# Splitting the first two adjacency chunks during the item-feature prologue, and an earlier schedule for the layernorm, transpose and extra-matmul stages of each block

A Trainium2 kernel in raw Bass, reviewed for correctness before it was run.

## The reference

~~~python
import numpy as np
import jax
import jax.numpy as jnp
def _softmax(x, axis=-1):
    return jax.nn.softmax(x, axis=axis)
def _gelu(x):
    return jax.nn.gelu(x, approximate=True)
def _silu(x):
    return jax.nn.silu(x)
def _sigmoid(x):
    return jax.nn.sigmoid(x)
def _layernorm(x, axis=-1, eps=1e-05):
    m = jnp.mean(x, axis=axis, keepdims=True)
    v = jnp.var(x, axis=axis, keepdims=True)
    return (x - m) / jnp.sqrt(v + eps)
def _scatter_add(tgt, idx, src, axis=0):
    return tgt.at[idx].add(src)
def _segment_sum(src, seg, n):
    return jax.ops.segment_sum(src, seg, n)
kernel_name = 'mk_adj_preln_d1_adj_r2_c908dc'
def setup_inputs(seed: int=0):
    np.random.seed(seed)
    _w = jnp.asarray
    def _rec_inputs():
        import jax
        import jax.numpy as jnp
        _gk = jax.random.key(seed)
        x = -8.776e-05 + 1 * jax.random.normal(jax.random.fold_in(_gk, 1), (10000, 128), jnp.float32)
        _a = jax.random.bernoulli(jax.random.fold_in(_gk, 2), 0.0002, (10000, 10000))
        _a = jnp.logical_or(_a, jnp.eye(10000, dtype=bool))
        _af = _a.astype(jnp.float32)
        _af = _af * jax.random.uniform(jax.random.fold_in(_gk, 3), (10000, 10000), jnp.float32, 0.05, 1)
        adj = _af
        return (x, adj)
    x, adj = _rec_inputs()
    def _L0_gnn_setup():
        import jax, jax.numpy as jnp
        import numpy as np
        N_USER = 10000
        N_ITEM = 10000
        HID = 128
        key = jax.random.key(seed)
        k1, k2, k3, k4, k5, k6, k7 = jax.random.split(key, 7)
        scale = 1.0 / np.sqrt(HID)
        return {'user_feat': jax.random.normal(k1, (N_USER, HID), dtype=jnp.float32), 'item_feat': jax.random.normal(k2, (N_ITEM, HID), dtype=jnp.float32), 'adj': jax.random.uniform(k3, (N_USER, N_ITEM), dtype=jnp.float32), 'W_item': jax.random.uniform(k4, (HID, HID), dtype=jnp.float32, minval=-scale, maxval=scale), 'b_item': jax.random.uniform(k5, (HID,), dtype=jnp.float32, minval=-scale, maxval=scale), 'W_user': jax.random.uniform(k6, (HID, HID), dtype=jnp.float32, minval=-scale, maxval=scale), 'b_user': jax.random.uniform(k7, (HID,), dtype=jnp.float32, minval=-scale, maxval=scale)}
    _L0_gnn_all = _L0_gnn_setup()
    _L0_gnn_in = {k: v for k, v in _L0_gnn_all.items() if k in ('item_feat', 'W_item', 'b_item', 'W_user', 'b_user')}
    del _L0_gnn_all
    return {'x': x, 'adj': adj, 'L0_gnn_item_feat': _L0_gnn_in['item_feat'], 'L0_gnn_W_item': _L0_gnn_in['W_item'], 'L0_gnn_b_item': _L0_gnn_in['b_item'], 'L0_gnn_W_user': _L0_gnn_in['W_user'], 'L0_gnn_b_user': _L0_gnn_in['b_user']}
def reference(x, adj, L0_gnn_item_feat, L0_gnn_W_item, L0_gnn_b_item, L0_gnn_W_user, L0_gnn_b_user):
    import jax
    import jax.numpy as jnp
    def _L0_gnn_ref(user_feat, item_feat, adj, W_item, b_item, W_user, b_user):
        import jax, jax.numpy as jnp
        import numpy as np
        N_USER = 10000
        N_ITEM = 10000
        HID = 128
        h = item_feat @ W_item.T + b_item
        b = user_feat @ W_user.T + b_user
        return jax.nn.relu(adj @ h + b)
    h = jnp.maximum(_layernorm(x, axis=-1), 0.0)
    x = x + _L0_gnn_ref(h, L0_gnn_item_feat, adj, L0_gnn_W_item, L0_gnn_b_item, L0_gnn_W_user, L0_gnn_b_user)
    return x
_drawn_inputs = setup_inputs
def setup_inputs(seed=0):
    import zlib
    import numpy as np
    out = dict(_drawn_inputs(seed))
    spreads = {}
    factors = {}
    for name, (base, spread) in spreads.items():
        noise = np.random.default_rng([zlib.crc32(name.encode()), seed]).standard_normal(out[name].shape)
        drawn = base * np.exp(spread * noise) if base else spread * noise
        out[name] = jnp.asarray(drawn.astype(out[name].dtype))
    for name, factor in factors.items():
        out[name] = (out[name] * factor).astype(out[name].dtype)
    return out
~~~

## The kernel before

This version passed the check below.

~~~python
import concourse.bass as bass
from concourse import mybir
from contextlib import ExitStack
USERS, ITEMS, HID = 10000, 10000, 128
P = 128
BLOCKS = 20
UB = USERS // BLOCKS
XT = 4
UT = UB // XT
TILES = ITEMS // P
REST = ITEMS - TILES * P
CHUNKS = 20
CT = -(-TILES // CHUNKS)
CUT = [CT] * (CHUNKS - 1) + [TILES - CT * (CHUNKS - 1)]
LAST_CUT = CUT[:-2] + [2, 2, 1, 1]
ROW = 2112
HG = 6
GROUPS = TILES // HG
BANK_TILES = HG // 2
BIAS_HI, BIAS_LO = 0, 32
EPS = 1e-5
RAW_SLOTS, HI_SLOTS, LO_SLOTS, FEAT_SLOTS = 5, 4, 2, 5
RAW_USES = CHUNKS // RAW_SLOTS
REST_HI_HI, REST_LO_HI, REST_HI_LO = 0, 32, 64
CHUNK_BEHIND_GROUP = {4: 0, 7: 1, 10: 2}
RELU_AFTER, SUM_AFTER, STATS_AFTER, MOMENTS_AFTER, STD_AFTER, SCALE_AFTER, NORM_AFTER = 4, 5, 6, 7, 9, 10, 12
REST_AFTER = 3
TRANSPOSE_BEFORE, EVACUATE_AFTER, EXTRA_BEFORE = 13, 15, 18
STORE_BEFORE = 9
def gnn_kernel(nc, adjt, adjt_rest, featt, xt, w_item_t, w_user_t, b_item, b_user, out):
    fp32, fp32r = mybir.dt.float32, mybir.dt.float32r
    ALU, ACT = mybir.AluOpType, mybir.ActivationFunctionType
    ctx = ExitStack()
    with ctx:
        def sb(name, shape, dt=fp32):
            return ctx.enter_context(nc.sbuf_tensor(name, shape, dt))
        def pb(name, shape):
            return ctx.enter_context(nc.psum_tensor(name, shape, fp32))
        def sem(name):
            return ctx.enter_context(nc.semaphore(name))
        adj_raw = sb("adj_raw", [P, RAW_SLOTS, CT * UB])
        adj_hi = sb("adj_hi", [P, HI_SLOTS, CT * UB], fp32r)
        adj_lo = sb("adj_lo", [P, LO_SLOTS, CT * UB], fp32r)
        rest_raw = sb("rest_raw", [P, 2, UB])
        rest_split = sb("rest_split", [P, UB], fp32r)
        h_hi = sb("h_hi", [P, TILES, HID], fp32r)
        h_lo = sb("h_lo", [P, TILES, HID], fp32r)
        h_rest = sb("h_rest", [P, HID])
        h_rest_split = sb("h_rest_split", [P, HID], fp32r)
        feat = sb("feat", [P, FEAT_SLOTS, HG * P])
        feat_rest = sb("feat_rest", [P, REST])
        w_item = sb("w_item", [P, HID])
        w_user = sb("w_user", [P, HID])
        w_user_hi = sb("w_user_hi", [P, HID], fp32r)
        w_user_lo = sb("w_user_lo", [P, HID], fp32r)
        ones = sb("ones", [P, P], fp32r)
        bias_item = sb("bias_item", [1, BANK_TILES * HID])
        bias_split = sb("bias_split", [P, BANK_TILES * HID], fp32r)
        bias_user = sb("bias_user", [P, 1])
        identity = sb("identity", [P, P])
        eps = sb("eps", [P, 1])
        x = sb("x", [P, 2, XT * HID])
        stats = sb("stats", [P, XT, 6])
        mean_var = sb("mean_var", [P, XT, 2])
        std = sb("std", [P, XT])
        rstd = sb("rstd", [P, XT])
        neg_mean_rstd = sb("neg_mean_rstd", [P, XT])
        norm = sb("norm", [P, XT * HID])
        norm_t_hi = sb("norm_t_hi", [P, UB], fp32r)
        norm_t_lo = sb("norm_t_lo", [P, UB], fp32r)
        result = sb("result", [P, 2, UB])
        acc = [pb(f"acc{i}", [P, 512]) for i in range(2)]
        ph = [pb(f"ph{i}", [P, 2, 512]) for i in range(2)]
        px = pb("px", [P, 512])
        pn = pb("pn", [P, 512])
        adj_in = [sem(f"adj_in{s}") for s in range(RAW_SLOTS)]
        rest_in = [sem(f"rest_in{s}") for s in range(2)]
        x_in = [sem(f"x_in{s}") for s in range(2)]
        feat_in = [sem(f"feat_in{s}") for s in range(FEAT_SLOTS)]
        bias_in = sem("bias_in")
        weights_in = sem("weights_in")
        later_weights_in = sem("later_weights_in")
        bias_zeroed = sem("bias_zeroed")
        zeroed = sem("zeroed")
        identity_ready = sem("identity_ready")
        hi_ready = sem("hi_ready")
        lo_ready = sem("lo_ready")
        chunk_used = sem("chunk_used")
        bias_hi_ready = sem("bias_hi_ready")
        bias_lo_ready = sem("bias_lo_ready")
        h_product = sem("h_product")
        h_hi_ready = sem("h_hi_ready")
        h_lo_ready = sem("h_lo_ready")
        rest_product = sem("rest_product")
        h_rest_ready = sem("h_rest_ready")
        h_rest_hi_ready = sem("h_rest_hi_ready")
        h_rest_lo_ready = sem("h_rest_lo_ready")
        w_user_hi_ready = sem("w_user_hi_ready")
        w_user_lo_ready = sem("w_user_lo_ready")
        tile_stats = sem("tile_stats")
        moments_ready = sem("moments_ready")
        std_ready = sem("std_ready")
        rstd_ready = sem("rstd_ready")
        scales_ready = sem("scales_ready")
        norm_ready = sem("norm_ready")
        x_transposed = sem("x_transposed")
        norm_transposed = sem("norm_transposed")
        norm_t_hi_ready = sem("norm_t_hi_ready")
        norm_t_lo_ready = sem("norm_t_lo_ready")
        rest_hi_ready = sem("rest_hi_ready")
        rest_lo_ready = sem("rest_lo_ready")
        relu_ready = sem("relu_ready")
        result_ready = sem("result_ready")
        stored = sem("stored")
        def uses(b, parity):
            return b * 8 + (16 if parity == 0 else 8)
        def blocks(eng, body):
            body(0, 0, CUT)
            body(1, 1, CUT)
            with eng.Fori(1, BLOCKS // 2 - 1) as pair:
                body(pair * 2, 0, CUT)
                body(pair * 2 + 1, 1, CUT)
            body(BLOCKS - 2, 0, CUT)
            body(BLOCKS - 1, 1, LAST_CUT)
        def known(b, value):
            return isinstance(b, int) and b == value
        def of_group(h, g):
            return h[:, g * HG:(g + 1) * HG, :].rearrange("p (i t) n -> p i (t n)", i=2)
        block = ctx.enter_context(nc.Block())
        @block.sync
        def _(sp):
            def load_group(g):
                if g >= FEAT_SLOTS:
                    sp.wait_ge(h_product, g - FEAT_SLOTS + 1)
                sp.dma_start(feat[:, g % FEAT_SLOTS, :],
                             featt[:, g * HG * P:(g + 1) * HG * P]).then_inc(feat_in[g % FEAT_SLOTS], 16)
            def load_chunk(b, c, cut):
                k, width = sum(cut[:c]), cut[c] * UB
                sp.dma_start(adj_raw[:, c % RAW_SLOTS, 0:width],
                             adjt[b, k // CT, :, k % CT * UB:k % CT * UB + width]).then_inc(adj_in[c % RAW_SLOTS], 16)
            def one_block(b, parity, cut):
                first, second = known(b, 0), known(b, 1)
                for c, n in enumerate(cut):
                    if not first or c >= RAW_SLOTS:
                        sp.wait_ge(lo_ready, b * CHUNKS + (c - RAW_SLOTS + 1))
                    if not first or c not in CHUNK_BEHIND_GROUP.values():
                        load_chunk(b, c, cut)
                    if c == 1:
                        if not first and not second:
                            sp.wait_ge(chunk_used, b * CHUNKS - CHUNKS)
                        sp.dma_start(x[:, parity, :], xt[b, :, :]).then_inc(x_in[parity], 16)
                        sp.dma_start(rest_raw[0:REST, parity, :], adjt_rest[b, :, :]).then_inc(rest_in[parity], 16)
                    if c == STORE_BEFORE and not first:
                        sp.wait_ge(result_ready, b)
                        sp.dma_start(out[b - 1, :, :], result[:, 1 - parity, :]).then_inc(stored, 16)
            sp.dma_start(bias_item[:, :], b_item).then_inc(bias_in, 16)
            sp.dma_start(w_item[:, :], w_item_t).then_inc(weights_in, 16)
            for g in range(GROUPS):
                load_group(g)
                if g in CHUNK_BEHIND_GROUP:
                    load_chunk(0, CHUNK_BEHIND_GROUP[g], CUT)
            sp.dma_start(feat_rest[:, :], featt[:, TILES * P:ITEMS]).then_inc(later_weights_in, 16)
            sp.dma_start(w_user[:, :], w_user_t).then_inc(later_weights_in, 16)
            sp.dma_start(bias_user[:, :], b_user).then_inc(later_weights_in, 16)
            blocks(sp, one_block)
            sp.wait_ge(result_ready, BLOCKS)
            sp.dma_start(out[BLOCKS - 1, :, :], result[:, 1, :]).then_inc(stored, 16)
            sp.wait_ge(stored, 16 * BLOCKS)
        @block.gpsimd
        def _(pool):
            nc.gpsimd.memset(bias_split[:, :].bitcast(fp32), 0.0)
            nc.gpsimd.memset(ones[:, :].bitcast(fp32), 1.0).then_inc(bias_zeroed, 1)
            nc.gpsimd.memset(h_rest_split[:, :].bitcast(fp32), 0.0)
            nc.gpsimd.memset(rest_split[:, :].bitcast(fp32), 0.0)
            nc.gpsimd.memset(eps[:, :], EPS).then_inc(zeroed, 1)
            nc.gpsimd.memset(identity[:, :], 0.0).then_inc(identity_ready, 1)
            pool.wait_ge(identity_ready, 1)
            nc.gpsimd.affine_select(out=identity[:, :], in_=identity[:, :], compare_op=ALU.not_equal, fill=1.0,
                                    base=0, pattern=[[-1, P]], channel_multiplier=1).then_inc(identity_ready, 1)
        @block.scalar
        def _(act):
            def one_block(b, parity, cut):
                first, second = known(b, 0), known(b, 1)
                for c, n in enumerate(cut):
                    width = n * UB
                    act.wait_ge(adj_in[c % RAW_SLOTS], b * (16 * RAW_USES) + 16 * (c // RAW_SLOTS + 1))
                    if not first or c >= HI_SLOTS:
                        act.wait_ge(chunk_used, b * CHUNKS + (c - HI_SLOTS + 1))
                    nc.scalar.activation(adj_hi[:, c % HI_SLOTS, 0:width], adj_raw[:, c % RAW_SLOTS, 0:width],
                                         ACT.Copy).then_inc(hi_ready, 1)
                    if c == RELU_AFTER and not first:
                        finish(b - 1, 1 - parity, b * CHUNKS)
                    if c == REST_AFTER:
                        if first:
                            act.wait_ge(h_rest_ready, 1)
                            act.wait_ge(zeroed, 1)
                            for at in (REST_HI_HI, REST_HI_LO):
                                done = nc.scalar.activation(h_rest_split[at:at + REST, :], h_rest[0:REST, :], ACT.Copy)
                            done.then_inc(h_rest_hi_ready, 1)
                            act.wait_ge(later_weights_in, 16 * 3)
                            nc.scalar.activation(w_user_hi[:, :], w_user[:, :], ACT.Copy).then_inc(w_user_hi_ready, 1)
                        act.wait_ge(rest_in[parity], uses(b, parity))
                        if not first:
                            act.wait_ge(chunk_used, b * CHUNKS)
                        for at in (REST_HI_HI, REST_LO_HI):
                            done = nc.scalar.activation(rest_split[at:at + REST, :], rest_raw[0:REST, parity, :], ACT.Copy)
                        done.then_inc(rest_hi_ready, 1)
                    if c == STD_AFTER:
                        act.wait_ge(moments_ready, b + 1)
                        nc.scalar.activation(std[0:UT, :], mean_var[0:UT, :, 1], ACT.Sqrt,
                                             bias=eps[0:UT, :]).then_inc(std_ready, 1)
                    if c == NORM_AFTER:
                        act.wait_ge(scales_ready, b + 1)
                        if not first:
                            act.wait_ge(norm_transposed, b)
                        for t in range(XT):
                            done = nc.scalar.activation(norm[0:UT, t * HID:(t + 1) * HID],
                                                        x[0:UT, parity, t * HID:(t + 1) * HID], ACT.Relu,
                                                        bias=neg_mean_rstd[0:UT, t:t + 1],
                                                        scale=rstd[0:UT, t:t + 1])
                        done.then_inc(norm_ready, 1)
                    if c == EVACUATE_AFTER:
                        act.wait_ge(norm_transposed, b + 1)
                        if not first:
                            act.wait_ge(chunk_used, b * CHUNKS)
                        nc.scalar.activation(norm_t_hi[:, :], pn[:, 0:UB], ACT.Copy).then_inc(norm_t_hi_ready, 1)
            def finish(b, parity, chunks):
                act.wait_ge(chunk_used, chunks)
                if not known(b, 0):
                    act.wait_ge(stored, b * 16)
                nc.scalar.activation(result[:, parity, :], acc[parity][:, 0:UB], ACT.Relu,
                                     bias=bias_user[:, :]).then_inc(relu_ready, 1)
            act.wait_ge(bias_in, 16)
            act.wait_ge(bias_zeroed, 1)
            nc.scalar.activation(bias_split[BIAS_HI:BIAS_HI + 1, :], bias_item[:, :], ACT.Copy).then_inc(bias_hi_ready, 1)
            for g in range(GROUPS):
                act.wait_ge(h_product, g + 1)
                nc.scalar.activation(of_group(h_hi, g), ph[g % 2][:, :, 0:BANK_TILES * HID], ACT.Copy).then_inc(h_hi_ready, 1)
            blocks(act, one_block)
            finish(BLOCKS - 1, 1, BLOCKS * CHUNKS + len(LAST_CUT) - len(CUT))
        @block.vector
        def _(dve):
            def one_block(b, parity, cut):
                first, second = known(b, 0), known(b, 1)
                for c, n in enumerate(cut):
                    if first and c == 1:
                        dve.wait_ge(rest_product, 1)
                        nc.vector.tensor_copy(h_rest[0:REST, :], pn[0:REST, 0:HID]).then_inc(h_rest_ready, 1)
                    width = n * UB
                    if c == MOMENTS_AFTER:
                        dve.wait_ge(tile_stats, b + 1)
                    dve.wait_ge(hi_ready, b * CHUNKS + (c + 1))
                    if not first or c >= LO_SLOTS:
                        dve.wait_ge(chunk_used, b * CHUNKS + (c - LO_SLOTS + 1))
                    nc.vector.tensor_tensor(adj_lo[:, c % LO_SLOTS, 0:width], adj_raw[:, c % RAW_SLOTS, 0:width],
                                            adj_hi[:, c % HI_SLOTS, 0:width].bitcast(fp32),
                                            ALU.subtract).then_inc(lo_ready, 1)
                    if c == SUM_AFTER and not first:
                        finish(b - 1, 1 - parity)
                    if c == STATS_AFTER:
                        dve.wait_ge(x_in[parity], uses(b, parity))
                        for t in range(XT):
                            done = nc.vector.bn_stats(stats[0:UT, t, :], x[0:UT, parity, t * HID:(t + 1) * HID])
                        done.then_inc(tile_stats, 1)
                    if c == MOMENTS_AFTER:
                        for t in range(XT):
                            done = nc.vector.bn_aggr(mean_var[0:UT, t, :], stats[0:UT, t, :])
                        done.then_inc(moments_ready, 1)
                    if c == SCALE_AFTER:
                        dve.wait_ge(std_ready, b + 1)
                        if not first:
                            dve.wait_ge(norm_ready, b)
                        nc.vector.reciprocal(rstd[0:UT, :], std[0:UT, :]).then_inc(rstd_ready, 1)
                        dve.wait_ge(rstd_ready, b + 1)
                        nc.vector.scalar_tensor_tensor(out=neg_mean_rstd[0:UT, :], in0=mean_var[0:UT, :, 0],
                                                       scalar=-1.0, in1=rstd[0:UT, :], op0=ALU.mult,
                                                       op1=ALU.mult).then_inc(scales_ready, 1)
                    if c == REST_AFTER + 1:
                        if first:
                            dve.wait_ge(h_rest_hi_ready, 1)
                            nc.vector.tensor_tensor(h_rest_split[REST_LO_HI:REST_LO_HI + REST, :], h_rest[0:REST, :],
                                                    h_rest_split[REST_HI_HI:REST_HI_HI + REST, :].bitcast(fp32),
                                                    ALU.subtract).then_inc(h_rest_lo_ready, 1)
                            dve.wait_ge(w_user_hi_ready, 1)
                            nc.vector.tensor_tensor(w_user_lo[:, :], w_user[:, :], w_user_hi[:, :].bitcast(fp32),
                                                    ALU.subtract).then_inc(w_user_lo_ready, 1)
                        dve.wait_ge(rest_hi_ready, b + 1)
                        nc.vector.tensor_tensor(rest_split[REST_HI_LO:REST_HI_LO + REST, :], rest_raw[0:REST, parity, :],
                                                rest_split[REST_HI_HI:REST_HI_HI + REST, :].bitcast(fp32),
                                                ALU.subtract).then_inc(rest_lo_ready, 1)
                    if c == EVACUATE_AFTER + 1:
                        dve.wait_ge(norm_t_hi_ready, b + 1)
                        nc.vector.tensor_tensor(norm_t_lo[:, :], pn[:, 0:UB], norm_t_hi[:, :].bitcast(fp32),
                                                ALU.subtract).then_inc(norm_t_lo_ready, 1)
            def finish(b, parity):
                dve.wait_ge(relu_ready, b + 1)
                dve.wait_ge(x_transposed, b + 1)
                nc.vector.tensor_tensor(result[:, parity, :], result[:, parity, :], px[:, 0:UB],
                                        ALU.add).then_inc(result_ready, 1)
            dve.wait_ge(bias_hi_ready, 1)
            nc.vector.tensor_tensor(bias_split[BIAS_LO:BIAS_LO + 1, :], bias_item[:, :],
                                    bias_split[BIAS_HI:BIAS_HI + 1, :].bitcast(fp32), ALU.subtract).then_inc(bias_lo_ready, 1)
            for g in range(GROUPS):
                dve.wait_ge(h_hi_ready, g + 1)
                nc.vector.tensor_tensor(of_group(h_lo, g), ph[g % 2][:, :, 0:BANK_TILES * HID],
                                        of_group(h_hi, g).bitcast(fp32), ALU.subtract).then_inc(h_lo_ready, 1)
            blocks(dve, one_block)
            finish(BLOCKS - 1, 1)
        @block.tensor
        def _(pe):
            def one_block(b, parity, cut):
                first, second = known(b, 0), known(b, 1)
                for c, n in enumerate(cut):
                    if c == TRANSPOSE_BEFORE:
                        transpose(b, parity, first)
                    if c == EXTRA_BEFORE:
                        pe.wait_ge(rest_lo_ready, b + 1)
                        if first:
                            pe.wait_ge(h_rest_lo_ready, 1)
                            pe.wait_ge(w_user_lo_ready, 1)
                        into = acc[parity][:, 0:UB]
                        nc.tensor.matmul(into, h_rest_split[:, :], rest_split[:, :], start=False, stop=False)
                        pe.wait_ge(norm_t_lo_ready, b + 1)
                        nc.tensor.matmul(into, w_user_hi[:, :], norm_t_hi[:, :], start=False, stop=False)
                        nc.tensor.matmul(into, w_user_lo[:, :], norm_t_hi[:, :], start=False, stop=False)
                        nc.tensor.matmul(into, w_user_hi[:, :], norm_t_lo[:, :], start=False, stop=False)
                    if c == 0 and not first and not second:
                        pe.wait_ge(relu_ready, b - 1)
                    k0 = sum(cut[:c])
                    pe.wait_ge(hi_ready, b * CHUNKS + (c + 1))
                    for t in range(n):
                        moving = adj_hi[:, c % HI_SLOTS, t * UB:(t + 1) * UB]
                        nc.tensor.matmul(acc[parity][:, 0:UB], h_hi[:, k0 + t, :], moving,
                                         start=(c == 0 and t == 0), stop=False)
                        nc.tensor.matmul(acc[parity][:, 0:UB], h_lo[:, k0 + t, :], moving, start=False, stop=False)
                    pe.wait_ge(lo_ready, b * CHUNKS + (c + 1))
                    for t in range(n):
                        end = c == len(cut) - 1 and t == n - 1
                        done = nc.tensor.matmul(acc[parity][:, 0:UB], h_hi[:, k0 + t, :],
                                                adj_lo[:, c % LO_SLOTS, t * UB:(t + 1) * UB], start=False, stop=end)
                    done.then_inc(chunk_used, 1)
            def transpose(b, parity, first):
                pe.wait_ge(x_in[parity], uses(b, parity))
                if first:
                    pe.wait_ge(identity_ready, 2)
                    pe.wait_ge(h_rest_ready, 1)
                else:
                    pe.wait_ge(result_ready, b)
                for t in range(XT):
                    done = nc.tensor.transpose(px[:, t * UT:(t + 1) * UT], x[0:UT, parity, t * HID:(t + 1) * HID],
                                               identity[0:UT, 0:UT])
                done.then_inc(x_transposed, 1)
                pe.wait_ge(norm_ready, b + 1)
                if not first:
                    pe.wait_ge(norm_t_lo_ready, b)
                for t in range(XT):
                    done = nc.tensor.transpose(pn[:, t * UT:(t + 1) * UT], norm[0:UT, t * HID:(t + 1) * HID],
                                               identity[0:UT, 0:UT])
                done.then_inc(norm_transposed, 1)
            pe.wait_ge(bias_lo_ready, 1)
            pe.wait_ge(weights_in, 16)
            for g in range(GROUPS):
                pe.wait_ge(feat_in[g % FEAT_SLOTS], 16 * (g // FEAT_SLOTS + 1))
                if g >= 2:
                    pe.wait_ge(h_lo_ready, g - 1)
                for i in range(2):
                    nc.tensor.matmul(ph[g % 2][:, i, 0:BANK_TILES * HID], ones[:, :], bias_split[:, :], start=True, stop=False)
                    for u in range(BANK_TILES):
                        t = i * BANK_TILES + u
                        done = nc.tensor.matmul(ph[g % 2][:, i, u * HID:(u + 1) * HID],
                                                feat[:, g % FEAT_SLOTS, t * P:(t + 1) * P], w_item[:, :],
                                                start=False, stop=u == BANK_TILES - 1)
                done.then_inc(h_product, 1)
            pe.wait_ge(later_weights_in, 16 * 3)
            nc.tensor.matmul(pn[0:REST, 0:HID], ones[:, 0:REST], bias_split[:, 0:HID], start=True, stop=False)
            nc.tensor.matmul(pn[0:REST, 0:HID], feat_rest[:, :], w_item[:, :], start=False, stop=True).then_inc(rest_product, 1)
            pe.wait_ge(h_lo_ready, GROUPS)
            blocks(pe, one_block)
def kernel(x, adj, L0_gnn_item_feat, L0_gnn_W_item, L0_gnn_b_item, L0_gnn_W_user, L0_gnn_b_user):
    import numpy as np
    import concourse.bacc as bacc
    from concourse.bass_utils import run_bass_kernel_spmd
    x, adj = np.asarray(x), np.asarray(adj)
    cut = TILES * P
    x_tiles = np.zeros((BLOCKS, P, XT, HID), x.dtype)
    x_tiles[:, 0:UT] = x.reshape(BLOCKS, XT, UT, HID).transpose(0, 2, 1, 3)
    tiles = adj[:, 0:cut].reshape(BLOCKS, UB, TILES, P)
    adjt = np.zeros((BLOCKS, CHUNKS, P, ROW), adj.dtype)
    for c, n in enumerate(CUT):
        adjt[:, c, :, 0:n * UB].reshape(BLOCKS, P, n, UB)[...] = tiles[:, :, c * CT:c * CT + n].transpose(0, 3, 2, 1)
    arrays = {
        "adjt": adjt,
        "adjt_rest": np.ascontiguousarray(adj[:, cut:].reshape(BLOCKS, UB, REST).transpose(0, 2, 1)),
        "featt": np.ascontiguousarray(np.asarray(L0_gnn_item_feat).T),
        "xt": x_tiles.reshape(BLOCKS, P, XT * HID),
        "w_item_t": np.ascontiguousarray(np.asarray(L0_gnn_W_item).T),
        "w_user_t": np.ascontiguousarray(np.asarray(L0_gnn_W_user).T),
        "b_item": np.tile(np.asarray(L0_gnn_b_item), BANK_TILES).reshape(1, BANK_TILES * HID),
        "b_user": np.asarray(L0_gnn_b_user).reshape(HID, 1),
    }
    nc = bacc.Bacc("TRN2", target_bir_lowering=False, num_devices=1)
    args = [nc.dram_tensor(name, a.shape, mybir.dt.from_np(a.dtype), kind="ExternalInput").ap()
            for name, a in arrays.items()]
    out = nc.dram_tensor("out", (BLOCKS, HID, UB), mybir.dt.float32, kind="ExternalOutput").ap()
    gnn_kernel(nc, *args, out)
    r = run_bass_kernel_spmd(nc, [arrays], core_ids=[0])
    return np.ascontiguousarray(r.results[0]["out"].transpose(0, 2, 1)).reshape(USERS, HID)
~~~

## The change

The prologue computes h in 13 groups, and during the last eight of them ScalarE and VectorE now also split the first two adjacency chunks of block 0, one 500-column tile per group. TensorE can then start block 0 straight after its prologue matmuls. It waits for h chunk by chunk instead of for all 13 groups at once. Inside each block the layernorm, transpose and extra-matmul stages move to earlier chunks, with the rest-row split now behind the layernorm activation. The GpSimd memsets also signal one by one.

~~~diff
--- before.py
+++ after.py
@@ -22,11 +22,12 @@
 RAW_SLOTS, HI_SLOTS, LO_SLOTS, FEAT_SLOTS = 5, 4, 2, 5
 RAW_USES = CHUNKS // RAW_SLOTS
 REST_HI_HI, REST_LO_HI, REST_HI_LO = 0, 32, 64
 CHUNK_BEHIND_GROUP = {4: 0, 7: 1, 10: 2}
-RELU_AFTER, SUM_AFTER, STATS_AFTER, MOMENTS_AFTER, STD_AFTER, SCALE_AFTER, NORM_AFTER = 4, 5, 6, 7, 9, 10, 12
-REST_AFTER = 3
-TRANSPOSE_BEFORE, EVACUATE_AFTER, EXTRA_BEFORE = 13, 15, 18
+EARLY_CHUNKS = 2
+EARLY_GROUP = GROUPS - EARLY_CHUNKS * CT
+RELU_AFTER, SUM_AFTER, STATS_AFTER, MOMENTS_AFTER, STD_AFTER, SCALE_AFTER, NORM_AFTER = 4, 5, 2, 3, 5, 6, 8
+REST_AFTER, TRANSPOSE_BEFORE, EVACUATE_AFTER, EXTRA_BEFORE = 9, 10, 12, 15
 STORE_BEFORE = 9
 def gnn_kernel(nc, adjt, adjt_rest, featt, xt, w_item_t, w_user_t, b_item, b_user, out):
     fp32, fp32r = mybir.dt.float32, mybir.dt.float32r
     ALU, ACT = mybir.AluOpType, mybir.ActivationFunctionType
@@ -83,8 +84,9 @@
         bias_zeroed = sem("bias_zeroed")
         zeroed = sem("zeroed")
         identity_ready = sem("identity_ready")
         hi_ready = sem("hi_ready")
+        early_hi_ready = sem("early_hi_ready")
         lo_ready = sem("lo_ready")
         chunk_used = sem("chunk_used")
         bias_hi_ready = sem("bias_hi_ready")
         bias_lo_ready = sem("bias_lo_ready")
@@ -167,34 +169,35 @@
             sp.dma_start(out[BLOCKS - 1, :, :], result[:, 1, :]).then_inc(stored, 16)
             sp.wait_ge(stored, 16 * BLOCKS)
         @block.gpsimd
         def _(pool):
-            nc.gpsimd.memset(bias_split[:, :].bitcast(fp32), 0.0)
+            nc.gpsimd.memset(bias_split[:, :].bitcast(fp32), 0.0).then_inc(bias_zeroed, 1)
             nc.gpsimd.memset(ones[:, :].bitcast(fp32), 1.0).then_inc(bias_zeroed, 1)
-            nc.gpsimd.memset(h_rest_split[:, :].bitcast(fp32), 0.0)
-            nc.gpsimd.memset(rest_split[:, :].bitcast(fp32), 0.0)
+            nc.gpsimd.memset(h_rest_split[:, :].bitcast(fp32), 0.0).then_inc(zeroed, 1)
+            nc.gpsimd.memset(rest_split[:, :].bitcast(fp32), 0.0).then_inc(zeroed, 1)
             nc.gpsimd.memset(eps[:, :], EPS).then_inc(zeroed, 1)
             nc.gpsimd.memset(identity[:, :], 0.0).then_inc(identity_ready, 1)
             pool.wait_ge(identity_ready, 1)
             nc.gpsimd.affine_select(out=identity[:, :], in_=identity[:, :], compare_op=ALU.not_equal, fill=1.0,
                                     base=0, pattern=[[-1, P]], channel_multiplier=1).then_inc(identity_ready, 1)
         @block.scalar
         def _(act):
+            def round_adj(c, at, end):
+                return nc.scalar.activation(adj_hi[:, c % HI_SLOTS, at:end], adj_raw[:, c % RAW_SLOTS, at:end], ACT.Copy)
             def one_block(b, parity, cut):
                 first, second = known(b, 0), known(b, 1)
                 for c, n in enumerate(cut):
-                    width = n * UB
-                    act.wait_ge(adj_in[c % RAW_SLOTS], b * (16 * RAW_USES) + 16 * (c // RAW_SLOTS + 1))
-                    if not first or c >= HI_SLOTS:
-                        act.wait_ge(chunk_used, b * CHUNKS + (c - HI_SLOTS + 1))
-                    nc.scalar.activation(adj_hi[:, c % HI_SLOTS, 0:width], adj_raw[:, c % RAW_SLOTS, 0:width],
-                                         ACT.Copy).then_inc(hi_ready, 1)
+                    if not first or c >= EARLY_CHUNKS:
+                        act.wait_ge(adj_in[c % RAW_SLOTS], b * (16 * RAW_USES) + 16 * (c // RAW_SLOTS + 1))
+                        if not first or c >= HI_SLOTS:
+                            act.wait_ge(chunk_used, b * CHUNKS + (c - HI_SLOTS + 1))
+                        round_adj(c, 0, n * UB).then_inc(hi_ready, 1)
                     if c == RELU_AFTER and not first:
                         finish(b - 1, 1 - parity, b * CHUNKS)
                     if c == REST_AFTER:
                         if first:
                             act.wait_ge(h_rest_ready, 1)
-                            act.wait_ge(zeroed, 1)
+                            act.wait_ge(zeroed, 3)
                             for at in (REST_HI_HI, REST_HI_LO):
                                 done = nc.scalar.activation(h_rest_split[at:at + REST, :], h_rest[0:REST, :], ACT.Copy)
                             done.then_inc(h_rest_hi_ready, 1)
                             act.wait_ge(later_weights_in, 16 * 3)
@@ -205,8 +208,10 @@
                         for at in (REST_HI_HI, REST_LO_HI):
                             done = nc.scalar.activation(rest_split[at:at + REST, :], rest_raw[0:REST, parity, :], ACT.Copy)
                         done.then_inc(rest_hi_ready, 1)
                     if c == STD_AFTER:
+                        if first:
+                            act.wait_ge(zeroed, 3)
                         act.wait_ge(moments_ready, b + 1)
                         nc.scalar.activation(std[0:UT, :], mean_var[0:UT, :, 1], ACT.Sqrt,
                                              bias=eps[0:UT, :]).then_inc(std_ready, 1)
                     if c == NORM_AFTER:
@@ -230,32 +235,38 @@
                     act.wait_ge(stored, b * 16)
                 nc.scalar.activation(result[:, parity, :], acc[parity][:, 0:UB], ACT.Relu,
                                      bias=bias_user[:, :]).then_inc(relu_ready, 1)
             act.wait_ge(bias_in, 16)
-            act.wait_ge(bias_zeroed, 1)
+            act.wait_ge(bias_zeroed, 2)
             nc.scalar.activation(bias_split[BIAS_HI:BIAS_HI + 1, :], bias_item[:, :], ACT.Copy).then_inc(bias_hi_ready, 1)
             for g in range(GROUPS):
                 act.wait_ge(h_product, g + 1)
                 nc.scalar.activation(of_group(h_hi, g), ph[g % 2][:, :, 0:BANK_TILES * HID], ACT.Copy).then_inc(h_hi_ready, 1)
+                if g >= EARLY_GROUP:
+                    c, t = (g - EARLY_GROUP) // CT, (g - EARLY_GROUP) % CT
+                    if t == 0:
+                        act.wait_ge(adj_in[c], 16)
+                    round_adj(c, t * UB, (t + 1) * UB).then_inc(early_hi_ready if t < CT - 1 else hi_ready, 1)
             blocks(act, one_block)
             finish(BLOCKS - 1, 1, BLOCKS * CHUNKS + len(LAST_CUT) - len(CUT))
         @block.vector
         def _(dve):
+            def rest_of_adj(c, at, end):
+                return nc.vector.tensor_tensor(adj_lo[:, c % LO_SLOTS, at:end], adj_raw[:, c % RAW_SLOTS, at:end],
+                                               adj_hi[:, c % HI_SLOTS, at:end].bitcast(fp32), ALU.subtract)
             def one_block(b, parity, cut):
                 first, second = known(b, 0), known(b, 1)
                 for c, n in enumerate(cut):
                     if first and c == 1:
                         dve.wait_ge(rest_product, 1)
                         nc.vector.tensor_copy(h_rest[0:REST, :], pn[0:REST, 0:HID]).then_inc(h_rest_ready, 1)
-                    width = n * UB
                     if c == MOMENTS_AFTER:
                         dve.wait_ge(tile_stats, b + 1)
-                    dve.wait_ge(hi_ready, b * CHUNKS + (c + 1))
-                    if not first or c >= LO_SLOTS:
-                        dve.wait_ge(chunk_used, b * CHUNKS + (c - LO_SLOTS + 1))
-                    nc.vector.tensor_tensor(adj_lo[:, c % LO_SLOTS, 0:width], adj_raw[:, c % RAW_SLOTS, 0:width],
-                                            adj_hi[:, c % HI_SLOTS, 0:width].bitcast(fp32),
-                                            ALU.subtract).then_inc(lo_ready, 1)
+                    if not first or c >= EARLY_CHUNKS:
+                        dve.wait_ge(hi_ready, b * CHUNKS + (c + 1))
+                        if not first or c >= LO_SLOTS:
+                            dve.wait_ge(chunk_used, b * CHUNKS + (c - LO_SLOTS + 1))
+                        rest_of_adj(c, 0, n * UB).then_inc(lo_ready, 1)
                     if c == SUM_AFTER and not first:
                         finish(b - 1, 1 - parity)
                     if c == STATS_AFTER:
                         dve.wait_ge(x_in[parity], uses(b, parity))
@@ -303,8 +314,17 @@
             for g in range(GROUPS):
                 dve.wait_ge(h_hi_ready, g + 1)
                 nc.vector.tensor_tensor(of_group(h_lo, g), ph[g % 2][:, :, 0:BANK_TILES * HID],
                                         of_group(h_hi, g).bitcast(fp32), ALU.subtract).then_inc(h_lo_ready, 1)
+                if g >= EARLY_GROUP:
+                    c, t = (g - EARLY_GROUP) // CT, (g - EARLY_GROUP) % CT
+                    if t < CT - 1:
+                        dve.wait_ge(early_hi_ready, c * (CT - 1) + t + 1)
+                    else:
+                        dve.wait_ge(hi_ready, c + 1)
+                    done = rest_of_adj(c, t * UB, (t + 1) * UB)
+                    if t == CT - 1:
+                        done.then_inc(lo_ready, 1)
             blocks(dve, one_block)
             finish(BLOCKS - 1, 1)
         @block.tensor
         def _(pe):
@@ -326,8 +346,10 @@
                         nc.tensor.matmul(into, w_user_hi[:, :], norm_t_lo[:, :], start=False, stop=False)
                     if c == 0 and not first and not second:
                         pe.wait_ge(relu_ready, b - 1)
                     k0 = sum(cut[:c])
+                    if first:
+                        pe.wait_ge(h_lo_ready, -(-(k0 + n) // HG))
                     pe.wait_ge(hi_ready, b * CHUNKS + (c + 1))
                     for t in range(n):
                         moving = adj_hi[:, c % HI_SLOTS, t * UB:(t + 1) * UB]
                         nc.tensor.matmul(acc[parity][:, 0:UB], h_hi[:, k0 + t, :], moving,
@@ -373,9 +395,8 @@
                 done.then_inc(h_product, 1)
             pe.wait_ge(later_weights_in, 16 * 3)
             nc.tensor.matmul(pn[0:REST, 0:HID], ones[:, 0:REST], bias_split[:, 0:HID], start=True, stop=False)
             nc.tensor.matmul(pn[0:REST, 0:HID], feat_rest[:, :], w_item[:, :], start=False, stop=True).then_inc(rest_product, 1)
-            pe.wait_ge(h_lo_ready, GROUPS)
             blocks(pe, one_block)
 def kernel(x, adj, L0_gnn_item_feat, L0_gnn_W_item, L0_gnn_b_item, L0_gnn_W_user, L0_gnn_b_user):
     import numpy as np
     import concourse.bacc as bacc
~~~

## The check

The check is the build for the chip, then a run in the instruction-level simulator with its race detector on. The run must end, and the outputs must be finite and agree with the reference within bounds. The ways it can end:

A. it passes
B. a data race: two accesses to the same memory (SBUF, PSUM or DRAM) that nothing orders, a PSUM bank conflict among them
C. a semaphore race: a wait that different increments can meet, or an increment or clear that is not ordered with a wait and can change what the wait sees
D. deadlock or hang: instructions wait on each other for ever, whether the build finds the cycle, the simulator stops, or the run times out
E. NaN or inf turns up in an output or on the way
F. wrong values: finite, but they differ from the reference by more than the check allows
G. a read of memory that was never written or still holds another tile's data, or an access out of bounds
H. the build refuses the kernel: no space, an operand or instruction that the hardware rules do not allow, or a check of the builder such as low-precision accumulation
I. the chip stops the program with an error

## The review, before the run

**Early split, indices.** `EARLY_GROUP` is 13 - 2*4 = 5, so groups 5..12 map to (c, t) = (0, 0..3) and (1, 0..3). Both chunks have `CUT` 4, so all 2000 columns of `adj_hi` and `adj_lo` slots 0 and 1 are written. In block 0, c = 0 and 1 are then skipped by `if not first or c >= EARLY_CHUNKS` on both engines.

**Early split, counts.** ScalarE raises `early_hi_ready` three times per chunk and `hi_ready` once. VectorE waits for `c * (CT - 1) + t + 1`, that is 1, 2, 3 and then 4, 5, 6. For t = 3 it waits for `hi_ready` 1 or 2. `lo_ready` ends at 2, so c = 2 brings both counters to 3, as the `b * CHUNKS + (c + 1)` waits expect. Each counter has one producer.

**Partial signals.** TensorE waits only on `hi_ready` for all four slices, three of which signalled `early_hi_ready`. This relies on ScalarE completing in order. The previous version already relied on that: four `norm` activations carry one increment on the last. The four `bn_aggr` calls show the same for VectorE.

**adj_raw reuse.** Chunk 5 enters slot 0 after `lo_ready` 1. VectorE raises that after its last slice and after `hi_ready` 1, so both readers and ScalarE's `adj_in[0]` wait are past. No early chunk reuses an `adj_hi` or `adj_lo` slot.

**Prologue deadlock.** ScalarE's g = 5 wait needs chunk 0, issued behind group 4. Its g = 9 wait needs chunk 1, issued behind group 7, whose load needs only `h_product` 3. TensorE group g needs `h_lo_ready` g - 1, which depends only on earlier early-split work. There is no cycle.

**h readiness.** The removed `h_lo_ready` 13 wait is replaced by `-(-(k0 + n) // HG)`: 1 for tiles 0..3, 2 for tiles 4..7, 13 for the last chunk. `h_lo_ready` implies `h_hi`, since VectorE waited on `h_hi_ready`. Late `ph` reads use other banks than `acc`. The eight banks are two `acc`, four `ph`, `px` and `pn`.

**New stage order, per block:**
- Stats at c = 2 need `x`, issued after chunk 1's load. That load waits for `lo_ready` b*20 - 3, reached in the previous block.
- Moments c = 3, sqrt c = 5, scales c = 6 and norm c = 8 each wait on the earlier stage.
- The transposes before c = 10 need `norm_ready` (c = 8) and `result_ready` b (VectorE c = 5). ScalarE at c = 8 needs only `chunk_used` b*20 + 5.
- ScalarE evacuates `pn` at c = 12, needing nine used chunks; TensorE has finished ten when it transposes. VectorE's low part follows at c = 13.
- The extra matmuls before c = 15 need VectorE c = 10 and c = 13, which precede its c = 14 split. TensorE has already consumed that split.

**eps and zeroing.** The sqrt now precedes the rest stage, so it no longer inherits that stage's `zeroed` wait. The added `if first: act.wait_ge(zeroed, 3)` covers it, and three memsets raise that semaphore. `bias_zeroed` has two increments and a wait for 2.

**Single buffers across blocks.** `std` is rewritten after `moments_ready`, which VectorE issues after the previous reciprocal. `rstd` and `neg_mean_rstd` wait on `norm_ready` b. `norm` waits on `norm_transposed` b, and `rest_split` and `norm_t_hi` on `chunk_used` b*20. `px` waits on `result_ready` b, `pn` on `norm_t_lo_ready` b, and on `h_rest_ready` in block 0.

**x and rest_raw.** Reload waits for all chunks of block b - 2, after its extra matmuls and therefore after every reader.

**bias_user.** Its load is waited for at c = 9 of block 0; first use is in block 1.

**Last block.** `LAST_CUT` has 22 chunks; every stage index is at most 15.

**Numerics and build.** The split values are the same, in narrower pieces. Shapes, dtypes and start partitions follow existing forms, SBUF is unchanged, and one semaphore is added.

The least trusted place is the `early_hi_ready`/`hi_ready` split, where one chunk's completion is spread over two semaphores. The counts and the in-order argument close it.

Chances: A 90%, B 4%, C 1%, D 2%, E 0.5%, F 1%, G 0.5%, H 1%, I 0%.

Forecast: A.

## The result

The version passed the check.

## An earlier try

An earlier version of this change failed with a data race:

~~~text
RaceCondition: Single-core race (core 0)
READ(eps) without proper synchronization with prior op WRITE(eps) which is Pool instruction #9, but this READ is only synchronized with Pool instructions through #6.
Prior Instruction I-633 :  PL Memset out=[dt.float32@eps_set:[[1, 128], [1, 1]]] mode=Const constant=925353388  update:S[zeroed]++1
Current Instruction I-691 : ACT Activation wait:S[moments_ready]>=1 out=[dt.float32@std_set:[[4, 125], [1, 4]]] in=[dt.float32@mean_var_set+1:[[8, 125], [2, 4]], dt.float32@eps_set:[[1, 125], [1, 1]], 1, 0] func=ActivationFunctionType.Sqrt  update:S[std_ready]++1
~~~

From that version to this one:

~~~diff
--- before.py
+++ after.py
@@ -170,10 +170,10 @@
             sp.wait_ge(stored, 16 * BLOCKS)
         @block.gpsimd
         def _(pool):
-            nc.gpsimd.memset(bias_split[:, :].bitcast(fp32), 0.0)
+            nc.gpsimd.memset(bias_split[:, :].bitcast(fp32), 0.0).then_inc(bias_zeroed, 1)
             nc.gpsimd.memset(ones[:, :].bitcast(fp32), 1.0).then_inc(bias_zeroed, 1)
-            nc.gpsimd.memset(h_rest_split[:, :].bitcast(fp32), 0.0)
-            nc.gpsimd.memset(rest_split[:, :].bitcast(fp32), 0.0)
+            nc.gpsimd.memset(h_rest_split[:, :].bitcast(fp32), 0.0).then_inc(zeroed, 1)
+            nc.gpsimd.memset(rest_split[:, :].bitcast(fp32), 0.0).then_inc(zeroed, 1)
             nc.gpsimd.memset(eps[:, :], EPS).then_inc(zeroed, 1)
             nc.gpsimd.memset(identity[:, :], 0.0).then_inc(identity_ready, 1)
             pool.wait_ge(identity_ready, 1)
@@ -196,7 +196,7 @@
                     if c == REST_AFTER:
                         if first:
                             act.wait_ge(h_rest_ready, 1)
-                            act.wait_ge(zeroed, 1)
+                            act.wait_ge(zeroed, 3)
                             for at in (REST_HI_HI, REST_HI_LO):
                                 done = nc.scalar.activation(h_rest_split[at:at + REST, :], h_rest[0:REST, :], ACT.Copy)
                             done.then_inc(h_rest_hi_ready, 1)
@@ -209,6 +209,8 @@
                             done = nc.scalar.activation(rest_split[at:at + REST, :], rest_raw[0:REST, parity, :], ACT.Copy)
                         done.then_inc(rest_hi_ready, 1)
                     if c == STD_AFTER:
+                        if first:
+                            act.wait_ge(zeroed, 3)
                         act.wait_ge(moments_ready, b + 1)
                         nc.scalar.activation(std[0:UT, :], mean_var[0:UT, :, 1], ACT.Sqrt,
                                              bias=eps[0:UT, :]).then_inc(std_ready, 1)
@@ -234,7 +236,7 @@
                 nc.scalar.activation(result[:, parity, :], acc[parity][:, 0:UB], ACT.Relu,
                                      bias=bias_user[:, :]).then_inc(relu_ready, 1)
             act.wait_ge(bias_in, 16)
-            act.wait_ge(bias_zeroed, 1)
+            act.wait_ge(bias_zeroed, 2)
             nc.scalar.activation(bias_split[BIAS_HI:BIAS_HI + 1, :], bias_item[:, :], ACT.Copy).then_inc(bias_hi_ready, 1)
             for g in range(GROUPS):
                 act.wait_ge(h_product, g + 1)
~~~

## Which parts matter

Each of these was run through the same check:

- the change without its part at lines 185 to 209 (from `width = n * UB`) of the kernel before: failed with a data race ("RaceCondition: Single-core race (core 0) / READ(adj_raw) without proper synchronization with prior op WRITE(adj_raw) that updates adj_in0 to 32, but this READ only waited on adj_in0 >= 16. The prior op is SDMA packets on HWDGE queue of SP (qSPDynamicHW) engines 0,1,2,3,4,5,6,7,8,9,10,11,12,13,14,15 (#25 on engine 0). / Prior Instruction I-86 :  SP DMACopy wait:S[lo_ready]>=1 out=[dt.float32@adj_raw_set:[[10000, 128], [1, 2000]]] in=[dt.float32@adjt_set+1351680:[[2112, 128], [1, 2000]]] queue=qSPDynamicHW mode=Copy oob_is_err=True cce_op=AluOpType.bypass ")

## Why

**The eps read, settled by the earlier try.** In the kernel before, `REST_AFTER` was 3 and `STD_AFTER` was 9. ScalarE therefore passed `act.wait_ge(zeroed, 1)` at c = 3, before the square root read `eps` at c = 9. The new constants are 9 and 5, so the square root comes first.

The earlier try had no `zeroed` wait there, and the tool refused it: "READ(eps) without proper synchronization with prior op WRITE(eps) which is Pool instruction #9". The reader's only listed wait was `moments_ready`, which VectorE raises and which says nothing about the `eps` memset. In this version `if first:` with `act.wait_ge(zeroed, 3)` sits in front of the activation. The `eps` memset is the last of the three that raise `zeroed`.

With three increments, a wait left at 1 could be met by the `h_rest_split` memset alone (not run). The step from that try to this version also changed how the other memsets signal. The try does not show that those increments were needed, and the kernel before passed without them.

**The skipped chunks, settled by the run with a part left out.** Block 0 must not split chunks 0 and 1 again. ScalarE's guard is `if not first or c >= EARLY_CHUNKS:`. Without that part ScalarE rounds both chunks a second time inside block 0. By then VectorE may have raised `lo_ready` to 1 after the fourth early slice of chunk 0, so SP may already load into slot 0.

The report shows that load: its wait is `S[lo_ready]>=1`, and its source offset 1351680 is 5 * 128 * 2112, which is chunk 5 of block 0. ScalarE's wait for 16 cannot cover a load that raises the semaphore to 32. The part left out also held the new `zeroed` waits, so this run shows nothing about those.

**Slot reuse under the early split.** Chunk 5 waits for `lo_ready` 1. In the prologue VectorE raises `lo_ready` only on t = 3, after `dve.wait_ge(hi_ready, c + 1)`. That orders the load behind both readers of all four slices. An increment of `lo_ready` on every slice would let SP overwrite the slot early and put later counts off (not run).

**Two semaphores for one chunk.** ScalarE raises `early_hi_ready` for t = 0..2 and `hi_ready` for t = 3. VectorE waits for 1, 2, 3 and then 4, 5, 6. The prologue raises `hi_ready` and `lo_ready` twice each, and block 0 adds to them from c = 2 on, so `b * CHUNKS + (c + 1)` stays right. TensorE waits only for the last slice and relies on ScalarE and VectorE finishing in order. The passing run accepts this.

**h readiness.** TensorE's prologue at g = 12 already waits for `h_lo_ready` 11, which covers 66 tiles. VectorE raises `lo_ready` to 2 only after the `h_lo` write of group 12, and TensorE waits for that value in chunk 1. By this count all of `h_lo` is ordered before any chunk that needs groups 11 or 12. The new line with `-(-(k0 + n) // HG)` states the need directly; whether the check passes without it is not run.

**Stage order.** Stats, moments, square root, scales and norm lie at chunks 2, 3, 5, 6 and 8, each behind its producer. The transposes precede chunk 10, and ScalarE at c = 8 needs only five used chunks of that block. The extra matmuls before chunk 15 need VectorE's work after chunks 10 and 13. No wait points forward, and the run ended. Apart from the old placement in the kernel before, no other placement is run.

## On a chip

The simulator pass gives no chip result, and nothing shown measures whether the early split and the earlier stages save time. The Trainium skill's page on PSUM says that two engines in one bank and quadrant at once raise an error; the code keeps `ph`, `acc`, `px` and `pn` in separate banks and orders the engines within each by semaphores, but no chip run is shown.

## The review in hindsight

The forecast was right. The deciding step was "The sqrt now precedes the rest stage, so it no longer inherits that stage's zeroed wait." That is the fault on which the earlier try failed, found by comparing the old and new order of `STD_AFTER` and `REST_AFTER`. The review then counted three memsets against the wait for 3.

The other place with evidence was also covered. "Chunk 5 enters slot 0 after `lo_ready` 1" is the order that breaks when ScalarE rounds chunks 0 and 1 again, and the review noted that both engines skip them.

One point stayed shallow. The review presents the removed `h_lo_ready` wait as replaced by the ceiling formula. It does not mention that the prologue's wait for 11 and the `lo_ready` 2 of chunk 1 already give the same order. That does not touch the verdict. The place it trusted least, the split between `early_hi_ready` and `hi_ready`, held in the run.

## What to carry to other kernels

When stages are reordered on one engine, list every wait that a later stage had inherited from an earlier one, and check that it still comes first; here moving the square root ahead of the rest stage lost the wait that covered `eps`. When work moves into a prologue, the loop must skip it on the same trips, because its completion counter may already have released the input buffer to the next load. When a semaphore gains increments, raise each wait on it to a count that cannot be reached without the write being read.
